# A change to a kernel

A Trainium2 kernel in raw Bass. Each change is traced through the code before it is run; then its result is given, and at the end why.

## The inputs

From the reference program:

~~~python
kernel_name = 'mk_dlrm_tower_d1_rec_r8_4e80d6'
~~~

The reference program's inputs, by name, type and shape:

~~~text
dense_ctx: float32 [512, 16]
ids: int32 [512, 39]
tbl_0: float32 [1000, 16]
tbl_1: float32 [125000, 16]
tbl_2: float32 [125000, 16]
tbl_3: float32 [1250, 16]
tbl_4: float32 [12500, 16]
tbl_5: float32 [12500, 16]
tbl_6: float32 [12500, 16]
tbl_7: float32 [1000, 16]
tbl_8: float32 [12500, 16]
tbl_9: float32 [1000, 16]
tbl_10: float32 [1000, 16]
tbl_11: float32 [12500, 16]
tbl_12: float32 [125000, 16]
tbl_13: float32 [1000, 16]
tbl_14: float32 [12500, 16]
tbl_15: float32 [1250, 16]
tbl_16: float32 [125000, 16]
tbl_17: float32 [1250, 16]
tbl_18: float32 [1000, 16]
tbl_19: float32 [1000, 16]
tbl_20: float32 [12500, 16]
tbl_21: float32 [1000, 16]
tbl_22: float32 [1250, 16]
tbl_23: float32 [1250, 16]
tbl_24: float32 [125000, 16]
tbl_25: float32 [1250, 16]
tbl_26: float32 [1000, 16]
tbl_27: float32 [12500, 16]
tbl_28: float32 [1250, 16]
tbl_29: float32 [1000, 16]
tbl_30: float32 [12500, 16]
tbl_31: float32 [1000, 16]
tbl_32: float32 [1250, 16]
tbl_33: float32 [12500, 16]
tbl_34: float32 [125000, 16]
tbl_35: float32 [125000, 16]
tbl_36: float32 [1250, 16]
tbl_37: float32 [1000, 16]
tbl_38: float32 [1250, 16]
W_top1: float32 [400, 512]
b_top1: float32 [512]
W_top2: float32 [512, 256]
b_top2: float32 [256]
W_top3: float32 [256, 1]
L0_rec_f0: float32 [1521, 128]
L0_rec_f1: float32 [4992, 128]
L0_rec_f2: float32 [4992, 128]
~~~

## The kernel

This version passes the check below. Parts that the changes do not touch are left out, as marked.

~~~python
from contextlib import ExitStack
import concourse.bass as bass
from concourse import mybir
F32 = mybir.dt.float32
F32R = mybir.dt.float32r
I32 = mybir.dt.int32
ALU = mybir.AluOpType
ACT = mybir.ActivationFunctionType
AX = mybir.AxisListType
B, F, D = 512, 39, 16
M = 128
BB = 32
NBLK = B // BB
COLS = BB * D
TILES = 4
TB = BB // TILES
SHIFTS = (F + 1) // 2
SPT = 3
L0T = -(-SHIFTS // SPT)
ROWS = SPT * F
FPC = 4
CH = -(-F // FPC)
GF = 4
NG = -(-F // GF)
FX = F + 1
PATTERN = ["adaadadaad", "adaadadaad", "adaadadaad", "adaadadaad"]
D_RING, A_RING = 2, 3
D_OFF = [sum(p.count("d") for p in PATTERN[:t]) for t in range(TILES + 1)]
A_OFF = [sum(p.count("a") for p in PATTERN[:t]) for t in range(TILES + 1)]
ND, NA = D_OFF[TILES], A_OFF[TILES]
SLOTS = max(p.count("a") for p in PATTERN)
assert ND % D_RING == 0 and NA % A_RING == 0
assert all(p.count("a") == SLOTS and p.count("d") <= SLOTS for p in PATTERN)
L0_AT = {(0, 6): [0], (0, 8): [1], (1, 2): [2], (1, 3): [3], (1, 7): [4], (2, 1): [5], (2, 3): [6]}
L0_AT_FIRST = {(2, 8): [0, 1], (2, 9): [2], (3, 2): [3], (3, 3): [4], (3, 6): [5], (3, 7): [6]}
TURN_AT = (0, 8)
TURN_AT_FIRST = (2, 5)
FIRST_AT = {(0, 6): 1, (1, 0): 2, (1, 7): 3}
FIRST_HIGH_AT = {(0, 1): 1, (1, 2): 2, (2, 1): 3}
FIRST_Z0_AT = {(0, 0): 1, (0, 1): 2, (0, 2): 3}
SECOND_Z0_AT = {(2, 0): [0, 1], (2, 1): [2], (2, 2): [3], (2, 3): [4], (3, 0): [5, 6]}
FIRST_LOW_AT = {(0, 2): 1, (1, 0): 2, (2, 0): 3}
TFPC = 16
TCH = -(-F // TFPC)
TGATHERS = TILES * TCH
WARMING = 4
SECOND_HIGH_AT = {(0, 0): 1, (0, 4): 2, (1, 0): 3}
SECOND_LOW_AT = {(0, 1): 1, (0, 2): 2, (0, 3): 3}
SECOND_ZH_AT = {(0, 1): 0, (0, 5): 1, (1, 0): 2, (1, 1): 3, (1, 2): 4, (1, 4): 5, (1, 5): 6}
L0_AT_SECOND = {(1, 2): [0], (1, 3): [1, 2], (1, 8): [3], (1, 9): [4], (2, 0): [5], (2, 2): [6]}
W0_MIX_AT = (1, 4)
W0H_AT_FIRST = (3, 1)
SPLIT = list(range(L0T))
L0_END = 6
NS = len(SPLIT)
HIGHS, LOWS = 4, 4
ZH_AT = {(0, 0): 3, (0, 4): 4, (1, 2): 5, (1, 3): 6}
ZH_EARLY_AT = {(2, 2): 0, (2, 5): 1, (3, 5): 2}
assert sorted([*ZH_AT.values(), *ZH_EARLY_AT.values()]) == SPLIT
SUM_AT = (2, 0)
SUM_AT_FIRST = (3, 1)
HIGH_AT = {(2, 3): 0, (3, 1): 1, (3, 4): 2}
HIGH_AT_FIRST = {(3, 5): 0}
LOW_AT = {(2, 3): 0, (3, 1): 1, (3, 3): 2}
LOW_AT_FIRST = {(3, 2): 0}
SCALARS_AT = {(2, 3): 0, (3, 1): 1, (3, 2): 2}
SCALARS_AT_FIRST = {(3, 2): 0, (3, 3): 1, (3, 5): 2}
PIECES = [(0, 2), (2, 4), (4, L0T)]
LAST = BB * (F - FPC * (CH - 1))
assert BB * FPC == 128 and SHIFTS % FPC == 0
SCR_DMAS = 3
FIRST_WRITES, FIRST_LOADS = 4, 1 + SPT
FIRST_PIECE_DMAS = [2 * SPT, SPT, SPT]
PIECE_DMAS = [2 * SPT + 2, SPT + 3, SPT + 1]
XF, XN = 10, 128 - ROWS
XOFF = [18, 21, 29, 32]
MOVED = {7: (3, 10, 18), 10: (0, 10, 21)}
MIXED = L0T - 1
# ... lines 79 to 85 left out
def on_pool(f):
    return f % 4 == 3
def turn(f, pool):
    return sum(on_pool(i) == pool for i in range(f + 1))
def rows_of(k):
    return F * len(range(SPT * k, min(SPT * k + SPT, SHIFTS)))
def pair_rows(k):
    return 128 if k < len(XOFF) else ROWS
def loads(i, b):
    return 16 * (FIRST_PIECE_DMAS[i] + PIECE_DMAS[i] * (b - 1))
def starts(b):
    return isinstance(b, int) and b == 0
def second(b):
    return isinstance(b, int) and b == 1
def fresh(b):
    return isinstance(b, int) and b == 2
def in_halves(b):
    return not isinstance(b, int) or b >= 2
def build(nc, tables, ids, w0a, w0b, w0pa, w0pb, w1, w2, wt1, bt1, wt2, bt2, wt3, dense, mask, ident, out):
    scratch = nc.dram_tensor("x0_rows", (F + SHIFTS, BB, D), F32, kind="Internal").ap()
    scr_rows = scratch.rearrange("f b d -> f (b d)")
    scr_first = nc.dram_tensor("x0_rows_first", (TILES, F + SHIFTS, TB * D), F32, kind="Internal").ap()
    H1T, H2T = wt1.shape[1] // 128, wt2.shape[1] // 128
    with ExitStack() as ctx:
        def sb(name, shape, dt=F32):
            return ctx.enter_context(nc.sbuf_tensor(name, shape, dt))
        def sem(name):
            return ctx.enter_context(nc.semaphore(name))
        w1h = sb("w1h", [128, F * M], F32R)
        w1l = sb("w1l", [128, F * M], F32R)
# ... lines 116 to 147 left out
        w1raw = graw[:, 0:F * M]
        wt1raw = wt1_sb[:, :, :].rearrange("p k n -> p (k n)")
        w0p = wt1raw[:, 0:L0T * M]
        w0pb_raw = wt1raw[:, L0T * M:2 * L0T * M]
# ... lines 152 to 160 left out
        def high_slot(i):
            return z0h[0:pair_rows(i), COLS * (i % HIGHS):COLS * (i % HIGHS) + COLS]
        def low_slot(i):
            return z0l[0:pair_rows(i), COLS * (i % LOWS):COLS * (i % LOWS) + COLS]
        def lanes(w, j):
            at = 2 * M * (j // 2) + j % 2
            return w[:, at:at + 2 * M - 1:2]
        def w2_slot(w, i):
            at = M * W2_CHUNK * (i % W2_RING)
            return w[:, at:at + M * (W2_CHUNKS[i][1] - W2_CHUNKS[i][0])]
        def gram_slot(w, f):
            at = M * W2_CHUNK * W2_RING + B * (f % L2_RING)
            return w[:, at:at + B]
        def w2_part(a, b):
            if b <= W2_EARLY:
                return w2early[:, M * a:M * b]
            return w2late[:, M * (a - W2_EARLY):M * (b - W2_EARLY)]
        psd = [ctx.enter_context(nc.psum_tensor(f"psd{i}", [128, 512], F32)) for i in range(D_RING)]
        psa = [ctx.enter_context(nc.psum_tensor(f"psa{i}", [128, 512], F32)) for i in range(A_RING)]
        ps0 = ctx.enter_context(nc.psum_tensor("ps0", [128, 512], F32))
        pst = ctx.enter_context(nc.psum_tensor("pst", [128, 512], F32))
        psg = ctx.enter_context(nc.psum_tensor("psg", [128, 512], F32))
        ids_in, w0_in, ident_in, mask_in, const_in, mlp_in, wt2_in, w2a_in, w2b_in = (
            sem(n) for n in ("ids_in", "w0_in", "ident_in", "mask_in", "const_in", "mlp_in", "wt2_in", "w2a_in", "w2b_in"))
        w1_in = [sem(f"w1_in{i}") for i in range(3)]
        w0_summed = sem("w0_summed")
        w1h_ready = sem("w1h_ready")
        w1l_ready = sem("w1l_ready")
        ones_ready = sem("ones_ready")
        idx_ready = sem("idx_ready")
# ... lines 191 to 204 left out
        w0p_in = sem("w0p_in")
# ... lines 206 to 240 left out
        def _(sp):
            def rows_at(row, parts, n):
                return bass.AP(scr_rows.tensor, row * COLS, [[D, parts], [FPC * COLS, n], [1, D]])
            def rows_to_dram(b):
                if b in (1, 3):
                    src = emb_first[:, b // 2, :, :]
                    sp.wait_ge(gathered_first[b // 2], 16 * CH)
                else:
                    src = emb
                    sp.wait_ge(gathered, 16 * CH * (1 if b == 2 else b - 2))
                if b > 1:
                    for i, done in enumerate(loaded):
                        sp.wait_ge(done, loads(i, b - 1))
                sp.dma_start(rows_at(0, 128, CH - 1), src[:, 0:CH - 1, :]).then_inc(scr_written, 16)
                sp.dma_start(rows_at(FPC * (CH - 1), LAST, 1), src[0:LAST, CH - 1:CH, :]).then_inc(scr_written, 16)
                sp.dma_start(rows_at(F, 128, SHIFTS // FPC), src[:, 0:SHIFTS // FPC, :]).then_inc(scr_written, 16)
            def load_some(i, k, first, n, f, rows, row, step):
                src = bass.AP(scr_rows.tensor, row * COLS, [[COLS, rows], [step * COLS, n], [1, COLS]])
                sp.dma_start(pairs[F * k + f:F * k + f + rows, first:first + n, :], src).then_inc(loaded[i], 16)
            def load_piece(i, first, end):
                for k in range(SPT):
# ... lines 262 to 277 left out
            def load_rows(b):
                sp.wait_ge(scr_written, 16 * SCR_DMAS * b)
                for i, (first, end) in enumerate(PIECES):
                    sp.wait_ge(l0_steps, L0T * (b - 1) + end)
                    if b == 1:
                        for k in range(SPT):
                            n = min(end, len(range(k, SHIFTS, SPT))) - first
                            src = bass.AP(scr_rows.tensor, (k + SPT * first) * COLS, [[COLS, F], [SPT * COLS, n], [1, COLS]])
                            sp.dma_start(pairs[F * k:F * k + F, first:first + n, :], src).then_inc(loaded[i], 16)
                    else:
                        load_piece(i, first, min(end, MIXED))
                    if i == 0:
                        if b == 1:
                            sp.wait_ge(z0_first, 2 * TILES)
                            sp.wait_ge(tr_first, TILES)
                        else:
                            sp.wait_ge(z0_ready, L0T * (b - 1))
                            sp.wait_ge(tr_done, b - 1)
                        for k in range(SPT):
                            sp.dma_start(x0t[F * k:F * k + F, :], scr_rows[0:F, :]).then_inc(loaded[0], 16)
                        if b > 1:
                            sp.dma_start(x0t[ROWS:128, :], scr_rows[XF:XF + XN, :]).then_inc(loaded[0], 16)
            def first_rows_to_dram(t):
                sp.wait_ge(gathered_tile[t], 16 * TCH)
                src = emb_tiles[:, TCH * t:TCH * t + TCH, :]
                row = [[D, 128], [TFPC * TB * D, TCH - 1], [1, D]]
                at = t * (F + SHIFTS) * TB * D
                sp.dma_start(bass.AP(scr_first.tensor, at, row), src[:, 0:TCH - 1, :]).then_inc(first_written[t], 16)
                last = TB * (F - TFPC * (TCH - 1))
                sp.dma_start(bass.AP(scr_first.tensor, at + TFPC * (TCH - 1) * TB * D, [[D, last], [1, D]]),
                             src[0:last, TCH - 1, :]).then_inc(first_written[t], 16)
                sp.dma_start(bass.AP(scr_first.tensor, at + F * TB * D, [[D, 128], [1, D]]),
                             src[:, 0, :]).then_inc(first_written[t], 16)
                rest = TB * (SHIFTS - TFPC)
                sp.dma_start(bass.AP(scr_first.tensor, at + (F + TFPC) * TB * D, [[D, rest], [1, D]]),
                             src[0:rest, 1, :]).then_inc(first_written[t], 16)
            def load_first_rows(t):
                sp.wait_ge(first_written[t], 16 * FIRST_WRITES)
                at = t * (F + SHIFTS) * TB * D
                c = slice(128 * t, 128 * t + 128)
                src = bass.AP(scr_first.tensor, at, [[0, SPT], [TB * D, F], [1, TB * D]])
                sp.dma_start(x0t[0:ROWS, c], src).then_inc(first_loaded[t], 16)
                for k in range(SPT):
                    n = len(range(k, SHIFTS, SPT))
                    src = bass.AP(scr_first.tensor, at + k * TB * D, [[TB * D, F], [SPT * TB * D, n], [1, TB * D]])
                    sp.dma_start(pairs[F * k:F * k + F, 0:n, c], src).then_inc(first_loaded[t], 16)
            sp.dma_start(ids_sb[:, :], ids).then_inc(ids_in, 16)
            sp.dma_start(ident_sb[0:ROWS, :], ident).then_inc(ident_in, 16)
            sp.dma_start(mask_sb[:, :], mask).then_inc(mask_in, 16)
            first_rows_to_dram(0)
            load_first_rows(0)
            first_rows_to_dram(1)
            first_rows_to_dram(2)
            load_first_rows(1)
            first_rows_to_dram(3)
            load_first_rows(2)
            load_first_rows(3)
            sp.dma_start(bt1_sb[:, :], bt1).then_inc(const_in, 16)
            sp.dma_start(bt2_sb[:, :], bt2).then_inc(const_in, 16)
            sp.dma_start(wt3_sb[:, :], wt3).then_inc(const_in, 16)
            sp.dma_start(w0p.rearrange("p (t m) -> p t m", m=M), w0pa).then_inc(w0p_in, 16)
            sp.dma_start(w0pb_raw.rearrange("p (t m) -> p t m", m=M), w0pb).then_inc(w0p_in, 16)
            for b in range(1, NBLK):
                rows_to_dram(b)
                load_rows(b)
            sp.wait_ge(w0_mixed, 2)
            sp.wait_ge(w0l_ready, 1)
            w2v = w2.rearrange("(f g) m -> g f m", g=128)
            sp.dma_start(wt1_sb[:, 0:3, :], wt1[0:384, :].rearrange("(k p) n -> p k n", p=128)).then_inc(mlp_in, 16)
            sp.dma_start(wt1_sb[0:16, 3, :], wt1[384:400, :]).then_inc(mlp_in, 16)
            sp.wait_ge(l0_steps, L0T * NBLK)
            sp.dma_start(w2early.rearrange("g (f m) -> g f m", m=M), w2v[:, 0:W2_EARLY, :]).then_inc(w2a_in, 16)
# ... lines 350 to 359 left out
        def _(pool):
            def row_numbers(b, at):
                pool.wait_ge(scr_written, 16 * SCR_DMAS * (b - 1))
                pool.tensor_tensor(idx[:, :], ids_sb[:, at], base_sb, ALU.add).then_inc(idx_ready, 1)
            def gather_early(i, c):
                n = BB * min(FPC, F - FPC * c)
                pool.indirect_dma_start(emb_first[0:n, i, c, :], None, tables,
                                        bass.IndirectOffsetOnAxis(idx_first[0:n, i, c:c + 1], 0)
                                        ).then_inc(gathered_first[i], 16)
            def gather(c):
                n = BB * min(FPC, F - FPC * c)
                pool.indirect_dma_start(emb[0:n, c, :], None, tables,
                                        bass.IndirectOffsetOnAxis(idx[0:n, c:c + 1], 0)).then_inc(gathered, 16)
            def z0(b, k):
                for i, (first, end) in enumerate(PIECES):
                    if k == first:
                        pool.wait_ge(loaded[i], loads(i, b))
                rows = pair_rows(k)
                pool.tensor_tensor(pairs[0:rows, k, :], x0t[0:rows, :], pairs[0:rows, k, :], ALU.mult).then_inc(z0_ready, 1)
            def pair_low_part(b, k):
                i = SPLIT.index(k)
                pool.wait_ge(z0h_ready, (b - 2) * NS + i + 1)
                if i >= LOWS:
                    pool.wait_ge(l0_steps, L0T * b + SPLIT[i - LOWS] + 1)
                elif not fresh(b):
                    pool.wait_ge(l0_steps, L0T * b)
                pool.tensor_tensor(low_slot(i), pairs[0:pair_rows(k), k, :], high_slot(i).bitcast(F32),
                                   ALU.subtract).then_inc(z0l_ready, 1)
            def mixed_low_part(b):
                pool.wait_ge(z0h_ready, (b - 2) * NS + MIXED + 1)
                mixed = high_slot(MIXED)[0:F, :]
                pool.tensor_tensor(mixed, pairs[0:F, MIXED, :], mixed.bitcast(F32), ALU.subtract).then_inc(z0l_ready, 1)
            def spread(b, t):
                T = b * TILES + t
                pool.wait_ge(x0c_ready, T + 1)
                if t >= 2 or not starts(b):
                    pool.wait_ge(g2_done, T - 1)
                pool.tensor_tensor(x0d[:, t % 2, :, :],
                                   x0c[:, t, :].unsqueeze(1).to_broadcast([128, TB, FX]),
                                   mask_sb[:, :].unsqueeze(2).to_broadcast([128, TB, FX]),
                                   ALU.mult).then_inc(x0d_ready, 1)
            def gather_tile(t, c):
                n = TB * min(TFPC, F - TFPC * c)
                i = TCH * t + c
                pool.indirect_dma_start(emb_tiles[0:n, i, :], None, tables,
                                        bass.IndirectOffsetOnAxis(idx_tiles[0:n, i:i + 1], 0)
                                        ).then_inc(gathered_tile[t], 16)
            def first_block():
                spread(0, 0)
                for c in range(5):
                    gather(c)
                spread(0, 1)
                for c in range(5, CH):
                    gather(c)
                spread(0, 2)
                for c in range(4):
                    gather_early(1, c)
                pool.wait_ge(w0p_in, 32)
                pool.tensor_tensor(w0p, w0p, w0pb_raw, ALU.add).then_inc(w0p_summed, 1)
                for c in range(4, 7):
                    gather_early(1, c)
                spread(0, 3)
                gather_early(1, 7)
                pool.wait_ge(w0h_ready, 1)
                pool.tensor_tensor(w0l[:, :], w0p, w0h[:, :].bitcast(F32), ALU.subtract).then_inc(w0l_ready, 1)
                z0(2, 0)
                gather_early(1, 8)
                z0(2, 1)
                gather_early(1, 9)
                z0(2, 2)
                z0(2, 3)
                pair_low_part(2, 0)
                pair_low_part(2, 1)
                pair_low_part(2, 2)
            def block_of(b, ahead, ahead2, gather_ahead, at=None):
                if ahead:
                    z0(b + 1, 4)
                    z0(b + 1, 5)
                    pair_low_part(b + 1, 3)
                if gather_ahead:
                    row_numbers(b + 3, at)
                if ahead:
                    z0(b + 1, 6)
                if gather_ahead:
                    pool.wait_ge(idx_ready, b + 4)
                spread(b, 0)
                if gather_ahead:
                    gather(0)
                if ahead:
                    pair_low_part(b + 1, 4)
                if gather_ahead:
                    gather(1)
                if ahead:
                    pair_low_part(b + 1, 5)
                    mixed_low_part(b + 1)
                if gather_ahead:
                    gather(2)
                spread(b, 1)
                if gather_ahead:
                    gather(3)
                if ahead2:
                    z0(b + 2, 0)
                if gather_ahead:
                    gather(4)
                spread(b, 2)
                if ahead2:
                    z0(b + 2, 1)
                if gather_ahead:
                    gather(5)
                if ahead2:
                    z0(b + 2, 2)
                if gather_ahead:
                    gather(6)
                if ahead2:
                    z0(b + 2, 3)
                if gather_ahead:
                    gather(7)
                spread(b, 3)
                if gather_ahead:
                    gather(8)
                if ahead2:
                    pair_low_part(b + 2, 0)
                    pair_low_part(b + 2, 1)
                if gather_ahead:
                    gather(9)
                if ahead2:
                    pair_low_part(b + 2, 2)
            pool.memset(x0c[:, :, F:FX], 1.0).then_inc(ones_ready, 1)
            pool.wait_ge(ids_in, 16)
            pool.tensor_tensor(idx_tiles[:, :], tile_ids, tile_base, ALU.add).then_inc(idx_ready, 1)
            pool.wait_ge(idx_ready, 1)
            for t in range(TILES):
                for c in range(TCH):
                    gather_tile(t, c)
            pool.tensor_tensor(idx_first[:, 0, :], ids_sb[:, 0:CH], base_sb, ALU.add).then_inc(idx_ready, 1)
            pool.tensor_tensor(idx_first[:, 1, :], ids_sb[:, 2 * CH:3 * CH], base_sb, ALU.add).then_inc(idx_ready, 1)
            pool.tensor_tensor(idx[:, :], ids_sb[:, CH:2 * CH], base_sb, ALU.add).then_inc(idx_ready, 1)
            pool.wait_ge(idx_ready, 4)
            for c in range(CH):
                gather_early(0, c)
            pool.wait_ge(table_ready, 1)
            pool.wait_ge(mask_in, 16)
            first_block()
            with pool.Fori(1, NBLK - 3) as b:
                block_of(b, True, True, True, bass.ds((b + 2) * CH, CH))
            block_of(NBLK - 3, True, True, False)
            block_of(NBLK - 2, True, False, False)
            block_of(NBLK - 1, False, False, False)
            pool.wait_ge(w2h_ready, 1)
            pool.tensor_tensor(w2_slot(w1l, 0), w2_part(*W2_CHUNKS[0]), w2_slot(w1h, 0).bitcast(F32),
                               ALU.subtract).then_inc(w2l_pool, 1)
            for f in range(F):
                if on_pool(f):
# ... lines 513 to 515 left out
                    pool.tensor_tensor(gram_slot(w1l, f), gram[:, f, :], gram_slot(w1h, f).bitcast(F32),
                                       ALU.subtract).then_inc(gl_pool, 1)
        @block.vector
        def _(dve):
            def z0_of_first(t):
                dve.wait_ge(first_loaded[t], 16 * FIRST_LOADS)
                c = slice(128 * t, 128 * t + 128)
                dve.tensor_tensor(pairs[0:ROWS, 0:L0T - 1, c], pairs[0:ROWS, 0:L0T - 1, c],
                                  x0t[0:ROWS, c].unsqueeze(1).to_broadcast([ROWS, L0T - 1, 128]), ALU.mult).then_inc(z0_first, 1)
                rows = rows_of(L0T - 1)
                dve.tensor_tensor(pairs[0:rows, L0T - 1, c], x0t[0:rows, c], pairs[0:rows, L0T - 1, c], ALU.mult).then_inc(z0_first, 1)
            def z0_of_second(k):
                for i, (first, end) in enumerate(PIECES):
                    if k == first:
                        dve.wait_ge(loaded[i], loads(i, 1))
                rows = rows_of(k)
                dve.tensor_tensor(pairs[0:rows, k, :], x0t[0:rows, :], pairs[0:rows, k, :], ALU.mult).then_inc(z0_ready, 1)
            def low_part(b, t):
                dve.wait_ge(x1h_ready, b * TILES + t + 1)
                c = slice(128 * t, 128 * t + 128)
                dve.tensor_tensor(x1l[:, c], ps0[:, c], x1h[:, c].bitcast(F32), ALU.subtract).then_inc(x1l_ready, 1)
            def sum_cur0(b, at):
                dve.wait_ge(l0_steps, L0T * (b + 1))
                dve.tensor_reduce(s0[:, at], ps0[:, :].rearrange("p (b d) -> p b d", d=D), AX.X,
                                  ALU.add).then_inc(s0_summed, 1)
            def sum_half(t, first, end):
                terms = parts[:, t % 2, :, :].rearrange("p k (j m i) -> p m (k j) i", m=M, i=2)
                return dve.tensor_reduce(cur1[:, t % 2, first:end], terms[:, first:end, :, :], AX.XY, ALU.add)
            def finish_first_half(b, t):
                T = b * TILES + t
                dve.wait_ge(act_prods, b * NA + A_OFF[t + 1])
                dve.wait_ge(acc_steps, b * ND + D_OFF[t + 1])
                if t >= 2 or not starts(b):
                    dve.wait_ge(g2_done, T - 1)
                sum_half(t, 0, M // 2)
            def finish_second_half(t):
                sum_half(t, M // 2, M).then_inc(c1_ready, 1)
            def block_of(b, ahead, at=None):
                for t in range(TILES):
                    T = b * TILES + t
                    groups = [g for g in range(NG) if PATTERN[t][g] == "d"]
                    for n, g in enumerate(groups):
                        d = D_OFF[t] + n
                        y = psd[d % D_RING]
                        if n == 0:
                            dve.wait_ge(x0c_ready, T + 1)
                        dve.wait_ge(act_prods, b * NA + A_OFF[t] + n + 1)
                        dve.wait_ge(y_d, b * ND + d + 1)
                        for j in range(min(GF, F - GF * g)):
                            acc = lanes(parts[:, t % 2, n, :], j)
                            op = dve.scalar_tensor_tensor(acc, y[:, M * j:M * j + M],
                                                          x0c[:, t, GF * g + j:GF * g + j + 1], acc,
                                                          ALU.mult, ALU.add)
                        op.then_inc(acc_steps, 1)
                        if (t, n) == (0, 0) and not starts(b) and not second(b):
                            low_part(b, TILES - 1)
                        if n == 0 and (t or not starts(b)):
                            finish_second_half((t - 1) % TILES)
                        if second(b) and (t, n) in SECOND_LOW_AT:
                            low_part(1, SECOND_LOW_AT[t, n])
                        if starts(b) and (t, n) in FIRST_LOW_AT:
                            low_part(b, FIRST_LOW_AT[t, n])
                            if FIRST_LOW_AT[t, n] == TILES - 1:
                                sum_cur0(0, slice(0, BB))
                        if starts(b) and (t, n) in FIRST_Z0_AT:
                            z0_of_first(FIRST_Z0_AT[t, n])
                        if starts(b):
                            for k in SECOND_Z0_AT.get((t, n), []):
                                z0_of_second(k)
                        if ahead:
                            if (t, n) == (SUM_AT_FIRST if starts(b) else SUM_AT):
                                sum_cur0(b + 1, at)
                            low_at = LOW_AT_FIRST if starts(b) else LOW_AT
                            if (t, n) in low_at:
                                low_part(b + 1, low_at[t, n])
                    finish_first_half(b, t)
            dve.memset(w0braw[0:F, 0, :], 0.0).then_inc(w0_summed, 1)
            dve.wait_ge(w0_summed, 1)
            dve.wait_ge(w0_in, 48)
            dve.tensor_tensor(w0s[0:ROWS, :, :], w0s[0:ROWS, :, :], w0braw[0:ROWS, :, :], ALU.add).then_inc(w0_summed, 1)
            def w1_low(k):
                c = slice(k * (F * M // 3), (k + 1) * (F * M // 3))
                dve.wait_ge(w1h_ready, k + 1)
                dve.tensor_tensor(w1l[:, c], w1raw[:, c], w1h[:, c].bitcast(F32), ALU.subtract).then_inc(w1l_ready, 1)
            w1_low(0)
            z0_of_first(0)
            w1_low(1)
            low_part(0, 0)
            w1_low(2)
            block_of(0, True, slice(BB, 2 * BB))
            block_of(1, True, slice(2 * BB, 3 * BB))
            with dve.Fori(2, NBLK - 2) as b:
                block_of(b, True, bass.ds((b + 1) * BB, BB))
            block_of(NBLK - 2, True, slice((NBLK - 1) * BB, NBLK * BB))
            block_of(NBLK - 1, False)
            finish_second_half(TILES - 1)
            for f in range(F):
                for i in range(1, len(W2_CHUNKS)):
                    if f == (W2_CHUNKS[i - 1][0] - W2_AHEAD if i > 1 else 0):
                        dve.wait_ge(w2h_ready, i + 1)
                        if i >= W2_RING:
                            dve.wait_ge(l2_steps, W2_CHUNKS[i - W2_RING][1])
                        dve.tensor_tensor(w2_slot(w1l, i), w2_part(*W2_CHUNKS[i]), w2_slot(w1h, i).bitcast(F32),
                                          ALU.subtract).then_inc(w2l_dve, 1)
                if not on_pool(f):
                    dve.wait_ge(gh_ready, f + 1)
                    if f >= L2_RING:
                        dve.wait_ge(l2_steps, f - L2_RING + 1)
                    dve.tensor_tensor(gram_slot(w1l, f), gram[:, f, :], gram_slot(w1h, f).bitcast(F32),
                                      ALU.subtract).then_inc(gl_dve, 1)
        @block.scalar
        def _(act):
            def pair_high_part(b, k):
                i = SPLIT.index(k)
                act.wait_ge(z0_ready, (b - 1) * L0T + k + 1)
                if i >= HIGHS:
                    act.wait_ge(l0_steps, L0T * b + SPLIT[i - HIGHS] + 1)
                elif not fresh(b):
                    act.wait_ge(l0_steps, L0T * b)
                act.activation(high_slot(i), pairs[0:pair_rows(k), k, :], ACT.Copy).then_inc(z0h_ready, 1)
            def high_part(b, t):
                c = slice(128 * t, 128 * t + 128)
                if starts(b) and t < TILES - 1:
                    act.wait_ge(l0_first, t + 1)
                elif starts(b):
                    act.wait_ge(l0_steps, L0T)
                elif t == 0:
                    act.wait_ge(l0_steps, L0T * (b + 1))
                    act.wait_ge(s0_summed, b + 1)
                else:
                    act.wait_ge(x1l_ready, b * TILES + t)
                if not starts(b):
                    act.wait_ge(y_d, (b - 1) * ND + D_OFF[t + 1])
                act.activation(x1h[:, c], ps0[:, c], ACT.Copy).then_inc(x1h_ready, 1)
            def scalars(b, t):
                if starts(b):
                    act.wait_ge(tr_first, t + 1)
                else:
                    act.wait_ge(tr_done, b)
                    act.wait_ge(acc_steps, (b - 1) * ND + D_OFF[t + 1])
                    act.wait_ge(act_prods, (b - 1) * NA + A_OFF[t + 1])
                    act.wait_ge(x0d_ready, (b - 1) * TILES + t + 1)
                act.activation(x0c[:, t, 0:F], pst[:, ROWS * t:ROWS * t + F], ACT.Copy).then_inc(x0c_ready, 1)
            def w0_mix():
                act.wait_ge(w0l_ready, 1)
                c = slice(M * MIXED, M * MIXED + M)
                act.activation(w0l[0:64, c], w0p[0:64, c], ACT.Copy).then_inc(w0_mixed, 1)
                act.activation(w0l[64:2 * F, c], w0p[64:2 * F, c], ACT.Copy).then_inc(w0_mixed, 1)
            def gram_out(T, at):
                act.wait_ge(g2_done, T + 1)
                act.activation(gram[:, :, at], psg[:, 0:TB * FX].rearrange("p (b f) -> p f b", f=FX),
                               ACT.Copy).then_inc(g2_copied, 1)
            def block_of(b, ahead, ahead2):
                for t in range(TILES):
                    T = b * TILES + t
                    groups = [g for g in range(NG) if PATTERN[t][g] == "a"]
                    for n, g in enumerate(groups):
                        a = A_OFF[t] + n
                        y = psa[a % A_RING]
                        act.wait_ge(y_a, b * NA + a + 1)
                        if n == 0:
                            act.wait_ge(x0c_ready, T + 1)
                            if t >= 2 or not starts(b):
                                act.wait_ge(c1_ready, T - 1)
                        dst = parts[:, t % 2, n, :]
                        for j in range(GF):
                            op = act.activation(lanes(dst, j), y[:, M * j:M * j + M], ACT.Copy,
                                                scale=x0c[:, t, GF * g + j:GF * g + j + 1])
                        op.then_inc(act_prods, 1)
                        if n == 1 and (t >= 2 or not starts(b)):
                            at = (slice((T - 2) * TB, (T - 1) * TB) if isinstance(T, int)
                                  else bass.ds((T - 2) * TB, TB))
                            gram_out(T - 2, at)
                        if ahead and not starts(b) and not second(b) and (t, n) in ZH_AT:
                            pair_high_part(b + 1, ZH_AT[t, n])
                        if ahead2 and not starts(b) and (t, n) in ZH_EARLY_AT:
                            pair_high_part(b + 2, ZH_EARLY_AT[t, n])
                        if starts(b) and (t, n) == W0H_AT_FIRST:
                            act.wait_ge(w0p_summed, 1)
                            act.activation(w0h[:, :], w0p, ACT.Copy).then_inc(w0h_ready, 1)
                        if second(b) and (t, n) == W0_MIX_AT:
                            w0_mix()
                        if second(b) and (t, n) in SECOND_HIGH_AT:
                            high_part(1, SECOND_HIGH_AT[t, n])
                        if second(b) and (t, n) in SECOND_ZH_AT:
                            pair_high_part(2, SECOND_ZH_AT[t, n])
                        if t == 0 and n == 0 and not starts(b) and not second(b):
                            high_part(b, 3)
                        if t == 0 and n == 1 and not starts(b):
                            scalars(b, 3)
                        if starts(b) and (t, n) in FIRST_HIGH_AT:
                            scalars(b, FIRST_HIGH_AT[t, n])
                            high_part(b, FIRST_HIGH_AT[t, n])
                        if ahead:
                            high_at = HIGH_AT_FIRST if starts(b) else HIGH_AT
                            if (t, n) in high_at:
                                high_part(b + 1, high_at[t, n])
                            scalars_at = SCALARS_AT_FIRST if starts(b) else SCALARS_AT
                            if (t, n) in scalars_at:
                                scalars(b + 1, scalars_at[t, n])
            act.wait_ge(ids_in, 16)
            act.dma_start(w0s[0:ROWS, :, :], w0a).then_inc(w0_in, 16)
            act.dma_start(w0braw[F:ROWS, 0, :], w0b[F:ROWS, 0, :]).then_inc(w0_in, 16)
            act.dma_start(w0braw[0:ROWS, 1:L0T, :], w0b[:, 1:L0T, :]).then_inc(w0_in, 16)
            third = F * M // 3
            w1v = w1.rearrange("(f g) m -> g f m", g=128)
            w1raw_v = w1raw.rearrange("g (f m) -> g f m", m=M)
            act.wait_ge(ones_ready, 1)
            act.activation(x0c[:, 0, F:FX], x0c[:, 0, F:FX], ACT.Copy).then_inc(table_ready, 1)
            for k in range(2):
                act.dma_start(w1raw_v[:, 13 * k:13 * k + 13, :], w1v[:, 13 * k:13 * k + 13, :]).then_inc(w1_in[k], 16)
            act.dma_start(w1raw_v[:, 26:F, :], w1v[:, 26:F, :]).then_inc(w1_in[2], 16)
            def w1_high(k):
                c = slice(k * third, (k + 1) * third)
                act.wait_ge(w1_in[k], 16)
                act.activation(w1h[:, c], w1raw[:, c], ACT.Copy).then_inc(w1h_ready, 1)
            w1_high(0)
            w1_high(1)
            scalars(0, 0)
            high_part(0, 0)
            w1_high(2)
            block_of(0, True, True)
            block_of(1, True, True)
            with act.Fori(2, NBLK - 2) as b:
                block_of(b, True, True)
            block_of(NBLK - 2, True, False)
            block_of(NBLK - 1, False, False)
            def w2_high(i):
                if i >= W2_RING:
                    act.wait_ge(l2_steps, W2_CHUNKS[i - W2_RING][1])
                if W2_CHUNKS[i][0] == W2_EARLY:
                    act.wait_ge(w2b_in, 16)
                act.activation(w2_slot(w1h, i), w2_part(*W2_CHUNKS[i]), ACT.Copy).then_inc(w2h_ready, 1)
            act.wait_ge(y_a, NBLK * NA)
            act.wait_ge(y_d, NBLK * ND)
# ... lines 751 to 757 left out
            for f in range(F):
# ... lines 759 to 761 left out
                if f >= L2_RING:
                    act.wait_ge(l2_steps, f - L2_RING + 1)
                act.activation(gram_slot(w1h, f), gram[:, f, :], ACT.Copy).then_inc(gh_ready, 1)
            act.wait_ge(l2_steps, F)
            act.activation(s2[:, :], psg[:, :], ACT.Copy).then_inc(s2_ready, 1)
            act.wait_ge(const_in, 16 * 3)
            act.wait_ge(c1_ready, NBLK * TILES)
# ... lines 769 to 774 left out
            act.wait_ge(y_done, 1)
            act.activation(y_sb[:, :], psg[0:1, :], ACT.Copy).then_inc(y_ready, 1)
        @block.tensor
        def _(pe):
            def layer0(b, k):
# ... lines 780 to 800 left out
                rows = F * len(range(SPT * k, min(SPT * k + SPT, SHIFTS)))
                pe.matmul(ps0[:, :], w0s[0:rows, k, :], pairs[0:rows, k, :], start=(k == 0), stop=(k == L0_END)).then_inc(l0_steps, 1)
            def first_tile(t):
                pe.wait_ge(first_loaded[t], 16 * FIRST_LOADS)
# ... lines 805 to 809 left out
                for k in range(L0T):
                    pe.wait_ge(z0_first, 2 * t + (2 if k == L0T - 1 else 1))
                    rows = rows_of(k)
                    op = pe.matmul(ps0[:, c], w0s[0:rows, k, :], pairs[0:rows, k, c], start=(k == 0), stop=(k == L0_END))
# ... lines 814 to 817 left out
            def turn_x0(b):
                pe.wait_ge(loaded[0], loads(0, b))
                pe.wait_ge(x0c_ready, b * TILES)
                for t in range(TILES):
                    op = pe.transpose(pst[:, ROWS * t:ROWS * t + ROWS], x0t[0:ROWS, 128 * t:128 * t + 128], ident_sb[0:ROWS, :])
                op.then_inc(tr_done, 1)
# ... lines 824 to 830 left out
            def block_of(b, ahead):
                for t in range(TILES):
                    T = b * TILES + t
                    d, a = D_OFF[t], A_OFF[t]
                    hi, lo = x1h[:, 128 * t:128 * t + 128], x1l[:, 128 * t:128 * t + 128]
                    pe.wait_ge(x1h_ready, T + 1)
                    for g in range(NG):
                        n = M * min(GF, F - GF * g)
                        c = slice(GF * M * g, GF * M * g + n)
                        if PATTERN[t][g] == "d":
                            y, full = psd[d % D_RING], y_d
                            if d >= D_RING or not starts(b):
                                pe.wait_ge(acc_steps, b * ND + d - D_RING + 1)
                            d += 1
                        else:
                            y, full = psa[a % A_RING], y_a
                            if a >= A_RING or not starts(b):
                                pe.wait_ge(act_prods, b * NA + a - A_RING + 1)
                            a += 1
                        if starts(b) and t == 0:
                            third = -(-(c.start + n) // (F * M // 3))
                            pe.wait_ge(w1h_ready, third)
                            pe.wait_ge(w1l_ready, third)
                        pe.matmul(y[:, 0:n], hi, w1h[:, c], start=True, stop=False)
                        pe.matmul(y[:, 0:n], hi, w1l[:, c], start=False, stop=False)
                        if g == 0:
                            pe.wait_ge(x1l_ready, T + 1)
                        pe.matmul(y[:, 0:n], lo, w1h[:, c], start=False, stop=True).then_inc(full, 1)
                        if ahead:
                            l0_at = L0_AT_FIRST if starts(b) else L0_AT_SECOND if second(b) else L0_AT
                            for k in l0_at.get((t, g), []):
                                layer0(b + 1, k)
                            if (t, g) == (TURN_AT_FIRST if starts(b) else TURN_AT):
                                turn_x0(b + 1)
                        if starts(b) and (t, g) in FIRST_AT:
                            first_tile(FIRST_AT[t, g])
                        if g == NG - 1 and (t or not starts(b)):
                            grams(T - 1, (t - 1) % TILES)
# ... lines 869 to 931 left out
def kernel(**inputs):
# ... lines 933 to 948 left out
    tile_base = np.tile(np.repeat(tile_row.reshape(TCH, TFPC).T, TB, axis=0), (1, TILES))
    f_of = np.arange(SPT * L0T * F).reshape(SPT * L0T, F) % F
    g_of = (f_of + np.arange(SPT * L0T)[:, None]) % F
    w0 = arr["L0_rec_f0"]
    def by_tile(rows):
        return np.ascontiguousarray(w0[rows.reshape(-1)].reshape(L0T, ROWS, M).transpose(1, 0, 2))
    pair_f = np.zeros((L0T, 128), np.int64)
# ... lines 956 to 971 left out
    assert len(pairs_used) == F * (F + 1) // 2 and used.sum() == len(pairs_used) + (SPT - 1) * F
    def packed(rows, there):
        return np.ascontiguousarray(np.where(there[:, :, None], w0[rows], 0).transpose(1, 0, 2).astype(np.float32))
    samples = np.arange(128)[:, None] // D == np.arange(TB)[None, :]
# ... lines 976 to 993 left out
    args = [nc.dram_tensor(k, v.shape, mybir.dt.from_np(v.dtype), kind="ExternalInput").ap() for k, v in arrays.items()]
    out = nc.dram_tensor("out_0", (B, 1), F32, kind="ExternalOutput").ap()
# ... lines 996 to 999 left out
~~~

## The check

Each version is built for the chip and then run in the instruction-level simulator with its race detector on. The run must end, and the outputs must be finite and agree with the reference within bounds. A version can fail by a data race, a semaphore race, a deadlock, NaN or inf, wrong values, a read of memory that it has not written, or a refusal by the build. The simulator fills memory that was never written with NaN and refuses most reads of bytes that still belong to an earlier tile. The race detector takes semaphore waits and drains, with what follows from them, as order. Queue order serves between TensorE's matmuls and transposes, except in the row-tile case below; on another engine it does not order a compute instruction's write after an earlier compute instruction's read, whatever the distance. It also counts as data races, when nothing orders them, two engines on one PSUM bank and 32-partition quadrant, reads included; two matmuls from different row tiles of one tiling mode into one bank and quadrant; and two Pool instructions in which different Q7 cores both read or both write the same 16 partitions, the cores being counted from each operand's start partition. A wait on an engine's compute instruction covers its earlier compute instructions. Most reads of SBUF or PSUM bytes last written under another tensor's name are refused, padding included.

## Change 1, to the kernel above

~~~diff
--- before.py
+++ after.py
@@ -32,23 +32,26 @@
 assert ND % D_RING == 0 and NA % A_RING == 0
 assert all(p.count("a") == SLOTS and p.count("d") <= SLOTS for p in PATTERN)
 L0_AT = {(0, 6): [0], (0, 8): [1], (1, 2): [2], (1, 3): [3], (1, 7): [4], (2, 1): [5], (2, 3): [6]}
-L0_AT_FIRST = {(2, 8): [0, 1], (2, 9): [2], (3, 2): [3], (3, 3): [4], (3, 6): [5], (3, 7): [6]}
+L0_AT_FIRST = {(2, 8): [0], (3, 0): [1], (3, 2): [2], (3, 4): [3], (3, 5): [4], (3, 7): [5], (3, 8): [6]}
 TURN_AT = (0, 8)
-TURN_AT_FIRST = (2, 5)
-FIRST_AT = {(0, 6): 1, (1, 0): 2, (1, 7): 3}
-FIRST_HIGH_AT = {(0, 1): 1, (1, 2): 2, (2, 1): 3}
-FIRST_Z0_AT = {(0, 0): 1, (0, 1): 2, (0, 2): 3}
-SECOND_Z0_AT = {(2, 0): [0, 1], (2, 1): [2], (2, 2): [3], (2, 3): [4], (3, 0): [5, 6]}
-FIRST_LOW_AT = {(0, 2): 1, (1, 0): 2, (2, 0): 3}
+TURN_AT_FIRST = (2, 6)
+FIRST_AT = {(0, 6): 1, (1, 0): 2, (1, 6): 3}
+FIRST_HIGH_AT = {(0, 2): 1, (1, 0): 2, (1, 3): 3}
+FIRST_Z0_AT = {(0, 0): 1, (0, 2): 2, (1, 0): 3}
+SECOND_Z0_AT = {(2, 0): [0, 1], (2, 1): [2], (2, 2): [3, 4], (2, 3): [5, 6]}
+FIRST_LOW_AT = {(0, 2): 1, (1, 0): 2, (1, 1): 3}
 TFPC = 16
 TCH = -(-F // TFPC)
 TGATHERS = TILES * TCH
 WARMING = 4
-SECOND_HIGH_AT = {(0, 0): 1, (0, 4): 2, (1, 0): 3}
-SECOND_LOW_AT = {(0, 1): 1, (0, 2): 2, (0, 3): 3}
-SECOND_ZH_AT = {(0, 1): 0, (0, 5): 1, (1, 0): 2, (1, 1): 3, (1, 2): 4, (1, 4): 5, (1, 5): 6}
-L0_AT_SECOND = {(1, 2): [0], (1, 3): [1, 2], (1, 8): [3], (1, 9): [4], (2, 0): [5], (2, 2): [6]}
-W0_MIX_AT = (1, 4)
+SUM_AT_SECOND = (3, 0)
+HIGH_AT_SECOND = {(3, 1): 0, (3, 3): 1, (3, 5): 2}
+LOW_AT_SECOND = {(3, 1): 0, (3, 2): 1, (3, 3): 2}
+SECOND_HIGH_AT = {(0, 0): 1, (0, 2): 2, (0, 3): 3}
+SECOND_LOW_AT = {(0, 0): 1, (0, 2): 2, (0, 3): 3}
+SECOND_ZH_AT = {(0, 4): 0, (0, 5): 1, (1, 1): 2, (1, 3): 3, (2, 0): 4, (2, 1): 5, (2, 3): 6}
+L0_AT_SECOND = {(1, 6): [0], (1, 8): [1], (2, 0): [2], (2, 2): [3], (2, 6): [4], (2, 8): [5], (3, 0): [6]}
+W0_MIX_AT = (0, 1)
 W0H_AT_FIRST = (3, 1)
 SPLIT = list(range(L0T))
 L0_END = 6
@@ -58,13 +61,13 @@
 ZH_EARLY_AT = {(2, 2): 0, (2, 5): 1, (3, 5): 2}
 assert sorted([*ZH_AT.values(), *ZH_EARLY_AT.values()]) == SPLIT
 SUM_AT = (2, 0)
-SUM_AT_FIRST = (3, 1)
+SUM_AT_FIRST = (3, 2)
 HIGH_AT = {(2, 3): 0, (3, 1): 1, (3, 4): 2}
-HIGH_AT_FIRST = {(3, 5): 0}
+HIGH_AT_FIRST = {(3, 4): 0}
 LOW_AT = {(2, 3): 0, (3, 1): 1, (3, 3): 2}
-LOW_AT_FIRST = {(3, 2): 0}
+LOW_AT_FIRST = {(3, 3): 0}
 SCALARS_AT = {(2, 3): 0, (3, 1): 1, (3, 2): 2}
-SCALARS_AT_FIRST = {(3, 2): 0, (3, 3): 1, (3, 5): 2}
+SCALARS_AT_FIRST = {(2, 2): 0, (2, 3): 1, (3, 0): 2}
 PIECES = [(0, 2), (2, 4), (4, L0T)]
 LAST = BB * (F - FPC * (CH - 1))
 assert BB * FPC == 128 and SHIFTS % FPC == 0
@@ -321,12 +324,18 @@
                     n = len(range(k, SHIFTS, SPT))
                     src = bass.AP(scr_first.tensor, at + k * TB * D, [[TB * D, F], [SPT * TB * D, n], [1, TB * D]])
                     sp.dma_start(pairs[F * k:F * k + F, 0:n, c], src).then_inc(first_loaded[t], 16)
+            def load_w1(i):
+                rows = w1.rearrange("(f g) m -> g f m", g=128)[:, 13 * i:13 * i + 13, :]
+                at = w1raw.rearrange("g (f m) -> g f m", m=M)[:, 13 * i:13 * i + 13, :]
+                sp.dma_start(at, rows).then_inc(w1_in[i], 16)
             sp.dma_start(ids_sb[:, :], ids).then_inc(ids_in, 16)
             sp.dma_start(ident_sb[0:ROWS, :], ident).then_inc(ident_in, 16)
             sp.dma_start(mask_sb[:, :], mask).then_inc(mask_in, 16)
             first_rows_to_dram(0)
             load_first_rows(0)
+            load_w1(1)
             first_rows_to_dram(1)
+            load_w1(2)
             first_rows_to_dram(2)
             load_first_rows(1)
             first_rows_to_dram(3)
@@ -335,11 +344,12 @@
             sp.dma_start(bt1_sb[:, :], bt1).then_inc(const_in, 16)
             sp.dma_start(bt2_sb[:, :], bt2).then_inc(const_in, 16)
             sp.dma_start(wt3_sb[:, :], wt3).then_inc(const_in, 16)
-            sp.dma_start(w0p.rearrange("p (t m) -> p t m", m=M), w0pa).then_inc(w0p_in, 16)
-            sp.dma_start(w0pb_raw.rearrange("p (t m) -> p t m", m=M), w0pb).then_inc(w0p_in, 16)
             for b in range(1, NBLK):
                 rows_to_dram(b)
                 load_rows(b)
+                if b == 1:
+                    sp.dma_start(w0p.rearrange("p (t m) -> p t m", m=M), w0pa).then_inc(w0p_in, 16)
+                    sp.dma_start(w0pb_raw.rearrange("p (t m) -> p t m", m=M), w0pb).then_inc(w0p_in, 16)
             sp.wait_ge(w0_mixed, 2)
             sp.wait_ge(w0l_ready, 1)
             w2v = w2.rearrange("(f g) m -> g f m", g=128)
@@ -431,6 +441,35 @@
                 pair_low_part(2, 0)
                 pair_low_part(2, 1)
                 pair_low_part(2, 2)
+            def second_block():
+                z0(2, 4)
+                z0(2, 5)
+                pair_low_part(2, 3)
+                z0(2, 6)
+                row_numbers(4, slice(3 * CH, 4 * CH))
+                pool.wait_ge(idx_ready, 5)
+                spread(1, 0)
+                for c in range(4):
+                    gather(c)
+                spread(1, 1)
+                pair_low_part(2, 4)
+                gather(4)
+                pair_low_part(2, 5)
+                gather(5)
+                mixed_low_part(2)
+                spread(1, 2)
+                z0(3, 0)
+                gather(6)
+                z0(3, 1)
+                gather(7)
+                z0(3, 2)
+                z0(3, 3)
+                spread(1, 3)
+                gather(8)
+                pair_low_part(3, 0)
+                pair_low_part(3, 1)
+                gather(9)
+                pair_low_part(3, 2)
             def block_of(b, ahead, ahead2, gather_ahead, at=None):
                 if ahead:
                     z0(b + 1, 4)
@@ -500,7 +539,8 @@
             pool.wait_ge(table_ready, 1)
             pool.wait_ge(mask_in, 16)
             first_block()
-            with pool.Fori(1, NBLK - 3) as b:
+            second_block()
+            with pool.Fori(2, NBLK - 3) as b:
                 block_of(b, True, True, True, bass.ds((b + 2) * CH, CH))
             block_of(NBLK - 3, True, True, False)
             block_of(NBLK - 2, True, False, False)
@@ -583,9 +623,9 @@
                             for k in SECOND_Z0_AT.get((t, n), []):
                                 z0_of_second(k)
                         if ahead:
-                            if (t, n) == (SUM_AT_FIRST if starts(b) else SUM_AT):
+                            if (t, n) == (SUM_AT_FIRST if starts(b) else SUM_AT_SECOND if second(b) else SUM_AT):
                                 sum_cur0(b + 1, at)
-                            low_at = LOW_AT_FIRST if starts(b) else LOW_AT
+                            low_at = LOW_AT_FIRST if starts(b) else LOW_AT_SECOND if second(b) else LOW_AT
                             if (t, n) in low_at:
                                 low_part(b + 1, low_at[t, n])
                     finish_first_half(b, t)
@@ -707,7 +747,7 @@
                             scalars(b, FIRST_HIGH_AT[t, n])
                             high_part(b, FIRST_HIGH_AT[t, n])
                         if ahead:
-                            high_at = HIGH_AT_FIRST if starts(b) else HIGH_AT
+                            high_at = HIGH_AT_FIRST if starts(b) else HIGH_AT_SECOND if second(b) else HIGH_AT
                             if (t, n) in high_at:
                                 high_part(b + 1, high_at[t, n])
                             scalars_at = SCALARS_AT_FIRST if starts(b) else SCALARS_AT
@@ -722,9 +762,7 @@
             w1raw_v = w1raw.rearrange("g (f m) -> g f m", m=M)
             act.wait_ge(ones_ready, 1)
             act.activation(x0c[:, 0, F:FX], x0c[:, 0, F:FX], ACT.Copy).then_inc(table_ready, 1)
-            for k in range(2):
-                act.dma_start(w1raw_v[:, 13 * k:13 * k + 13, :], w1v[:, 13 * k:13 * k + 13, :]).then_inc(w1_in[k], 16)
-            act.dma_start(w1raw_v[:, 26:F, :], w1v[:, 26:F, :]).then_inc(w1_in[2], 16)
+            act.dma_start(w1raw_v[:, 0:13, :], w1v[:, 0:13, :]).then_inc(w1_in[0], 16)
             def w1_high(k):
                 c = slice(k * third, (k + 1) * third)
                 act.wait_ge(w1_in[k], 16)
~~~

### Trace

1. The hunks, in order.
 - Tables: block 0 moves L0_AT_FIRST, TURN_AT_FIRST, FIRST_AT, FIRST_HIGH_AT, FIRST_Z0_AT, SECOND_Z0_AT and FIRST_LOW_AT (ps0, pst, pairs, x1h, x1l).
 - Tables for block 1: new SUM/HIGH/LOW_AT_SECOND; SECOND_HIGH, SECOND_LOW, SECOND_ZH_AT, L0_AT_SECOND and W0_MIX_AT move (z0h, z0l, ps0, w0l).
 - SUM, HIGH, LOW and SCALARS_AT_FIRST move.
 - SP: load_w1(1) and load_w1(2) write w1raw; the w0p loads move behind load_rows(1).
 - Pool: second_block replaces trip 1 of the loop, which now starts at 2.
 - DVE and ACT: they select the new tables for block 1.
 - ACT: it issues only w1 chunk 0.

2. Constants. "adaadadaad" has a at g=0,2,3,5,7,8 and d at 1,4,6,9. So NA=24, ND=16, SLOTS=6, D_OFF=0,4,8,12 and A_OFF=0,6,12,18. F=39 gives SHIFTS=20, L0T=7, CH=10. Every new ACT key has n at most 5 and every DVE key n at most 3, so none is skipped. Each of the L0 tables holds k=0..6 in order.

3. w1 loads. `load_w1(i)` copies rows 13i..13i+12, so i=1,2 give 13:26 and 26:39, the same ranges as before, each with its own w1_in[i]. ACT still waits 16 per chunk. Whether graw's bytes have another early user is in left-out lines; nothing printed shows one.

4. Do block 0's first tiles still progress? PE (0,6) runs first_tile(1), needing z0_first 4 from DVE (0,0). ACT (0,2) then waits l0_first 2, and DVE (0,2) does low_part(0,1), then z0_of_first(2). PE (1,0) runs first_tile(2) with z0_first 6. ACT (1,0) does high_part(0,2); DVE (1,0) does low_part(0,2), then z0_of_first(3). PE (1,6) needs acc_steps 5, given by DVE (1,0) before its low part, then z0_first 8. ACT (1,3) gets l0_steps 7. No cycle. The wait that keeps first_tile(3) off ps0 during low_part(0,2) is in first_tile's left-out lines, and first_tile itself is unchanged.

5. w0p behind load_rows(1). SP needs gathered_first[0]=160, from Pool's gather_early(0, c) calls, and l0_steps 7, z0_first 8 and tr_first 4, met by PE (1,6) and DVE (1,0). Pool stops at `pool.wait_ge(w0p_in, 32)` after spread(0,2), which needed only x0c_ready 3 and g2_done 1 (PE (1,9)). ACT (3,1) waits w0p_summed 1, and Pool then makes w0l. Nothing SP waits for lies behind this.

6. End of block 0. layer0(1,6) sits at PE (3,8), whose matmul needs act_prods 21 (ACT (3,2)). DVE (3,2) sums with l0_steps 14, ACT (3,4) does high_part(1,0) with s0_summed 2, and DVE (3,3) does low_part(1,0). scalars(1,0) at ACT (2,2) waits tr_done 1, given at PE (2,6), whose matmul needs acc_steps 9 from DVE (2,0). This advances.

7. Block 1, tile 0. ACT (0,0) does high_part(1,1) on x1l_ready 5; DVE (0,0) does low_part(1,1). ACT (0,1) runs gram_out(2), w0_mix (w0l_ready 1 comes from first_block) and scalars(1,3). ACT (0,2) waits x1l_ready 6; ACT (0,3) waits 7, given by DVE (0,2). ACT (0,4) and (0,5) do pair_high_part(2,0) and (2,1), on z0_ready 8 and 9. All met.

8. Block 1, tile 1. ACT (1,1) and (1,3) produce z0h 3 and 4. Pool finishes pair_low_part(2,2), enters second_block, makes z0(2,4), z0(2,5), pair_low_part(2,3), z0(2,6). row_numbers(4) waits scr_written 144, as trip b=1 did, and idx_ready 5 is 4+1. spread(1,0) gives x0d_ready 5 for the grams at PE (1,9). layer0(2,0) at PE (1,6) and layer0(2,1) at (1,8) bring l0_steps to 15 and 16.

9. Block 1, tile 2 on ACT. (2,0) does pair_high_part(2,4), with wait l0_steps 14+0+1=15, met. (2,1) does gram_out(4), then pair_high_part(2,5) with wait 16, met. At (2,2) the table SECOND_ZH_AT has no entry, but this unchanged line applies with b=1: `if ahead2 and not starts(b) and (t, n) in ZH_EARLY_AT`. ahead2 is True, and ZH_EARLY_AT holds (2,2): 0. So ACT calls pair_high_part(3, 0).

10. What does that call wait for? i=0 is below HIGHS and fresh(3) is false, so `act.wait_ge(l0_steps, L0T * b)` asks for 21. Count: block 0 gives 7, as high_part(0,3) waits L0T; layer0(1) brings 14; layer0(2,0..6) brings 21. Value 21 therefore needs layer0(2,6).

11. Where is layer0(2,6) now? L0_AT_SECOND puts it at PE (3,0). The matmul of (3,0) comes first, with a=18: `pe.wait_ge(act_prods, b * NA + a - A_RING + 1)` = 24+18-3+1 = 40. ACT's product at (2,2) is a=14 and makes act_prods 39. Product 40 is ACT (2,3), behind the blocked wait. PE cannot pass (3,0), l0_steps stops at 20 at most, and ACT cannot pass (2,2).

12. Could another route supply 21? ACT makes the high part for k=6, pair_high_part(2,6), only at SECOND_ZH_AT (2,3), also behind (2,2). Pool's mixed_low_part(2) waits z0h_ready 7, so it stalls as well. In the earlier tables k=6 was at PE (2,2), whose matmul needs act_prods 24+14-3+1=36, and its high part was at ACT (1,5), so 21 arrived. The left-out lines of layer0 can add waits but cannot remove PE's printed act_prods wait.

13. The rest, briefly. The block 2 tables place low_part(2,0..2) at DVE (3,1..3) and high_part(2,0..2) at ACT (3,1), (3,3), (3,5), with tile 3 in block 2. They are never reached. No unordered pair was found in the printed lines before the stall.

14. Weighing. The cycle is ACT (2,2) waiting l0_steps 21, PE (3,0) waiting act_prods 40, ACT (2,3). All are in-order queues with monotone counters, so it holds on every schedule. A race in the moved first tiles would need a wait absent from unseen lines, which is less likely. The forecast is a deadlock in block 1.

Verdict before the run: it deadlocks (chance of passing: 3 in 100).

### Result

The version deadlocked.

~~~text
DeadlockException: Deadlock detected!
simulate(): machine quiescent with 12 timeline(s) still parked — deadlock:
  Core 0: ACT waits for PL, PL waits for ACT.
  The program has branches, so an instruction said to be still to come may never run.
  Core 0: ACT is stuck at I-2248 (EventSemaphore, just before kernel.py:675): z0_ready (Sem139) is 14 and must be >= 15. PL I-782 (TensorTensor, kernel.py:388) would add 1, but comes 3 instructions after I-777, where PL is stuck; 20 more instructions would add to it.
  Core 0: PL is stuck at I-777 (TensorTensor, kernel.py:401): z0h_ready (Sem146) is 6 and must be >= 7. ACT I-2249 (Activation, kernel.py:675) would add 1, but comes 1 instruction after I-2248, where ACT is stuck; 14 more instructions would add to it.
  Core 0: DVE is stuck at I-1316 (EventSemaphore, just before kernel.py:606): act_prods (Sem157) is 39 and must be >= 40. ACT I-2254 (Activation, kernel.py:722) would add 1, but comes 5 instructions after I-2248, where ACT is stuck; 80 more instructions would add to it.
  Core 0: SP is stuck at I-182 (DMACopy, kernel.py:262): l0_steps (Sem148) is 20 and must be >= 21. PE I-3592 (Matmult, kernel.py:833) would add 1, but comes 5 instructions af
~~~

## Trying a fix

Steps 9 and 12 hold: pair_high_part(3, 0) parks ACT at z0_ready 14 of 15; Pool parks in mixed_low_part(2) at z0h_ready 6 of 7. DVE's act_prods 39 and SP's l0_steps 20 follow; the message is cut there. Block 1's early calls must follow pair_high_part(2, 6) and PE's release.

~~~diff
--- before.py
+++ after.py
@@ -60,4 +60,5 @@
 ZH_AT = {(0, 0): 3, (0, 4): 4, (1, 2): 5, (1, 3): 6}
 ZH_EARLY_AT = {(2, 2): 0, (2, 5): 1, (3, 5): 2}
+ZH_EARLY_AT_SECOND = {(2, 5): 0, (3, 0): 1, (3, 5): 2}
 assert sorted([*ZH_AT.values(), *ZH_EARLY_AT.values()]) == SPLIT
 SUM_AT = (2, 0)
@@ -729,6 +730,7 @@
                         if ahead and not starts(b) and not second(b) and (t, n) in ZH_AT:
                             pair_high_part(b + 1, ZH_AT[t, n])
-                        if ahead2 and not starts(b) and (t, n) in ZH_EARLY_AT:
-                            pair_high_part(b + 2, ZH_EARLY_AT[t, n])
+                        early_at = ZH_EARLY_AT_SECOND if second(b) else ZH_EARLY_AT
+                        if ahead2 and not starts(b) and (t, n) in early_at:
+                            pair_high_part(b + 2, early_at[t, n])
                         if starts(b) and (t, n) == W0H_AT_FIRST:
                             act.wait_ge(w0p_summed, 1)
~~~

At ACT (2,5) z0h_ready 7 and act_prods 42 have been given, so Pool reaches z0(3,0) and PE reaches layer0(2,6): z0_ready 15 and l0_steps 21 follow. The calls at (3,0) and (3,5) need only z0_ready 16 and 17. Order and totals of z0h_ready stay. The new tile 3 placements, never reached before, could hide a race, and layer0's left-out waits are unseen; neither looks likely. Chance of passing: 85 in 100.

The patched version passed the check.

The run confirms that the patched order builds, ends and passes the race detector; it was not run on a chip. The patch cures the fault and adds no wait. It gives up block 1's earlier start on block 3's high parts, and nothing of change 1. By the printed waits, ACT (2,4) would serve for k=0 too. The forecast's "need only z0_ready 16 and 17" is false: both calls also wait for l0_steps 21, by then met. Its "Order and totals of z0h_ready stay" holds only against the kernel before change 1: against change 1 the order differs, since `pair_high_part(3, 0)` moves behind `pair_high_part(2, 6)`.

## Why change 1 failed

The deciding rule comes from the code: a wait cannot be met when the increment it needs stands behind it in the same engine's program order, directly or through another engine. Before the change, k=6 at ACT (1,5) let Pool reach z0(3,0), and k=6 at PE (2,2) gave l0_steps 21; neither stood behind ACT (2,2). A chip would be harmed too: the Trainium skill, under "Debugging Trainium Hangs", lists unsatisfiable semaphore waits as a cause of hangs.

The trace in hindsight. The forecast of a deadlock was right, and steps 9, 11 and 12 hold its main parts: the unchanged call and what stands behind it.

Step 10 went straight to "asks for 21" and missed the earlier wait on z0_ready. Step 14 is false in "ACT (2,2) waiting l0_steps 21": ACT never got that far. The l0_steps cycle it describes is a real one that lies behind the first wait. Step 12 is false in "24+14-3+1=36": PE (2,2) has a=13, so the value is 35.

Step 4 left one race doubt to `first_tile`'s omitted lines. The patched version keeps those moved tiles and passed with the race detector on, which bears the step out.

To carry over. When a schedule table is moved for one block, check every other table still applied to that block: a call for a later block must not come ahead of the call whose result its waits depend on, and each of its waits needs testing in order.
